# Feeding the edge gathers of the GNN phase: index source, completion semaphores, and the release of gather slots on the sync and GPSIMD queues

A Trainium2 kernel in raw Bass, reviewed for correctness before it was run.

## The reference

~~~python
import numpy as np
import jax
import jax.numpy as jnp
def _softmax(x, axis=-1):
    return jax.nn.softmax(x, axis=axis)
def _gelu(x):
    return jax.nn.gelu(x, approximate=True)
def _silu(x):
    return jax.nn.silu(x)
def _sigmoid(x):
    return jax.nn.sigmoid(x)
def _layernorm(x, axis=-1, eps=1e-05):
    m = jnp.mean(x, axis=axis, keepdims=True)
    v = jnp.var(x, axis=axis, keepdims=True)
    return (x - m) / jnp.sqrt(v + eps)
def _scatter_add(tgt, idx, src, axis=0):
    return tgt.at[idx].add(src)
def _segment_sum(src, seg, n):
    return jax.ops.segment_sum(src, seg, n)
kernel_name = 'mk_gps_d1_gnn_r8_43831c'
def setup_inputs(seed: int=0):
    np.random.seed(seed)
    _w = jnp.asarray
    def _rec_inputs():
        import jax
        import jax.numpy as jnp
        _gk = jax.random.key(seed)
        x = -0.0002117 + 1 * jax.random.normal(jax.random.fold_in(_gk, 1), (6250, 256), jnp.float32)
        src = jax.random.randint(jax.random.fold_in(_gk, 2), (100000,), 0, 6250, jnp.int32)
        dst = jnp.minimum((6250 * jax.random.uniform(jax.random.fold_in(_gk, 3), (100000,)) ** 2.0).astype(jnp.int32), 49999)
        _o = jnp.argsort(dst, stable=True)
        src = src[_o]
        dst = dst[_o]
        return (x, src, dst)
    x, src, dst = _rec_inputs()
    def _L0_gnn_setup():
        import jax, jax.numpy as jnp
        import numpy as np
        N_NODES = 12500
        N_EDGES = 400000
        D_IN = 256
        D_OUT = 256
        key = jax.random.key(seed)
        k1, k2, k3, k4 = jax.random.split(key, 4)
        x = jax.random.normal(k1, (N_NODES, D_IN), dtype=jnp.float32)
        W = jax.random.normal(k2, (D_OUT, D_IN), dtype=jnp.float32) / np.sqrt(D_IN).astype(np.float32)
        bias = jnp.zeros((D_OUT,), dtype=jnp.float32)
        rows = jax.random.randint(k3, (N_EDGES,), 0, N_NODES, dtype=jnp.int32)
        cols = jax.random.randint(k4, (N_EDGES,), 0, N_NODES, dtype=jnp.int32)
        return {'x': x, 'W': W, 'bias': bias, 'rows': rows, 'cols': cols}
    _L0_gnn_all = _L0_gnn_setup()
    _L0_gnn_in = {k: v for k, v in _L0_gnn_all.items() if k in ('W', 'bias')}
    del _L0_gnn_all
    def _L0_mix_setup():
        import jax, jax.numpy as jnp
        import numpy as np
        B, N, C, H = (8, 2048, 256, 8)
        D = C // H
        GH = C // 4
        key = jax.random.key(seed)
        ks = jax.random.split(key, 6)
        s = 0.02
        return {'x': jax.random.normal(ks[0], (B, N, C), dtype=jnp.float32), 'Wqkv': jax.random.normal(ks[1], (C, 3 * C), dtype=jnp.float32) * s, 'Wproj': jax.random.normal(ks[2], (C, C), dtype=jnp.float32) * s, 'bproj': jnp.zeros((C,), dtype=jnp.float32), 'ln_g': jnp.ones((C,), dtype=jnp.float32), 'ln_b': jnp.zeros((C,), dtype=jnp.float32), 'Wg1': jax.random.normal(ks[3], (C, GH), dtype=jnp.float32) * s, 'bg1': jnp.zeros((GH,), dtype=jnp.float32), 'Wg2': jax.random.normal(ks[4], (GH, C), dtype=jnp.float32) * s, 'bg2': jnp.zeros((C,), dtype=jnp.float32)}
    _L0_mix_all = _L0_mix_setup()
    _L0_mix_in = {k: v for k, v in _L0_mix_all.items() if k in ('Wqkv', 'Wproj', 'bproj', 'ln_g', 'ln_b', 'Wg1', 'bg1', 'Wg2', 'bg2')}
    del _L0_mix_all
    def _L0_ffn_setup():
        import jax, jax.numpy as jnp
        import numpy as np
        B, S, D = (8, 512, 256)
        H = 4 * D
        CAPACITY = 0.5
        key = jax.random.key(seed)
        ks = jax.random.split(key, 6)
        x = jax.random.normal(ks[0], (B, S, D), dtype=jnp.float32)
        attention_mask = jnp.zeros((B, 1, 1, S), dtype=jnp.float32)
        wr = jax.random.normal(ks[1], (D, 1), dtype=jnp.float32) * 0.02
        br = jnp.zeros((1,), dtype=jnp.float32)
        w1 = jax.random.normal(ks[2], (D, H), dtype=jnp.float32) * 0.02
        b1 = jnp.zeros((H,), dtype=jnp.float32)
        w2 = jax.random.normal(ks[3], (H, D), dtype=jnp.float32) * 0.02
        b2 = jnp.zeros((D,), dtype=jnp.float32)
        return {'x': x, 'attention_mask': attention_mask, 'wr': wr, 'br': br, 'w1': w1, 'b1': b1, 'w2': w2, 'b2': b2}
    _L0_ffn_all = _L0_ffn_setup()
    _L0_ffn_in = {k: v for k, v in _L0_ffn_all.items() if k in ('attention_mask', 'wr', 'br', 'w1', 'b1', 'w2', 'b2')}
    del _L0_ffn_all
    return {'x': x, 'src': src, 'dst': dst, 'L0_gnn_W': _L0_gnn_in['W'], 'L0_gnn_bias': _L0_gnn_in['bias'], 'L0_mix_Wqkv': _L0_mix_in['Wqkv'], 'L0_mix_Wproj': _L0_mix_in['Wproj'], 'L0_mix_bproj': _L0_mix_in['bproj'], 'L0_mix_ln_g': _L0_mix_in['ln_g'], 'L0_mix_ln_b': _L0_mix_in['ln_b'], 'L0_mix_Wg1': _L0_mix_in['Wg1'], 'L0_mix_bg1': _L0_mix_in['bg1'], 'L0_mix_Wg2': _L0_mix_in['Wg2'], 'L0_mix_bg2': _L0_mix_in['bg2'], 'L0_ffn_attention_mask': _L0_ffn_in['attention_mask'], 'L0_ffn_wr': _L0_ffn_in['wr'], 'L0_ffn_br': _L0_ffn_in['br'], 'L0_ffn_w1': _L0_ffn_in['w1'], 'L0_ffn_b1': _L0_ffn_in['b1'], 'L0_ffn_w2': _L0_ffn_in['w2'], 'L0_ffn_b2': _L0_ffn_in['b2']}
def reference(x, src, dst, L0_gnn_W, L0_gnn_bias, L0_mix_Wqkv, L0_mix_Wproj, L0_mix_bproj, L0_mix_ln_g, L0_mix_ln_b, L0_mix_Wg1, L0_mix_bg1, L0_mix_Wg2, L0_mix_bg2, L0_ffn_attention_mask, L0_ffn_wr, L0_ffn_br, L0_ffn_w1, L0_ffn_b1, L0_ffn_w2, L0_ffn_b2):
    import jax
    import jax.numpy as jnp
    def _L0_gnn_ref(x, W, bias, rows, cols):
        import jax, jax.numpy as jnp
        import numpy as np
        N_NODES = 12500
        N_EDGES = 400000
        D_IN = 256
        D_OUT = 256
        n = x.shape[0]
        h = x @ W.T + bias
        deg = jax.ops.segment_sum(jnp.ones(rows.shape, x.dtype), rows, num_segments=n)
        norm = jax.lax.rsqrt(1.0 + deg)[:, None]
        h = norm * h
        agg = jax.ops.segment_sum(h[cols], rows, num_segments=n)
        h = agg + h
        return norm * h
    def _L0_mix_ref(x, Wqkv, Wproj, bproj, ln_g, ln_b, Wg1, bg1, Wg2, bg2):
        import jax, jax.numpy as jnp
        import numpy as np
        B, N, C, H = (8, 2048, 256, 8)
        D = C // H
        GH = C // 4
        b, n, c = x.shape
        h, d = (H, D)
        qkv = (x @ Wqkv).reshape(b, n, 3, h, d)
        q, k, v = (qkv[:, :, 0], qkv[:, :, 1], qkv[:, :, 2])
        k = jax.nn.softmax(k, axis=1)
        context = jnp.einsum('bnhd,bnhv->bhdv', k, v)
        out = jnp.einsum('bnhd,bhdv->bnhv', q, context).reshape(b, n, c)
        mu = jnp.mean(x, axis=-1, keepdims=True)
        var = jnp.var(x, axis=-1, keepdims=True)
        xn = (x - mu) * jax.lax.rsqrt(var + 1e-05) * ln_g + ln_b
        hgate = jax.nn.gelu(xn @ Wg1 + bg1, approximate=False)
        gate = jax.nn.sigmoid(hgate @ Wg2 + bg2)
        return out * gate @ Wproj + bproj
    def _L0_ffn_ref(x, attention_mask, wr, br, w1, b1, w2, b2):
        import jax, jax.numpy as jnp
        import numpy as np
        B, S, D = (8, 512, 256)
        H = 4 * D
        CAPACITY = 0.5
        b, s, d = x.shape
        weights = (jnp.einsum('bsd,do->bso', x, wr) + br)[..., 0]
        k = max(1, int(CAPACITY * s))
        kk = k - 1 if k > 1 else 1
        _, idx = jax.lax.top_k(weights, k)
        sel_idx = idx[:, :kk]
        sel = jnp.take_along_axis(x, sel_idx[:, :, None], axis=1)
        h = jax.nn.gelu(jnp.einsum('bkd,dh->bkh', sel, w1) + b1)
        y = jnp.einsum('bkh,hd->bkd', h, w2) + b2
        w_sel = jnp.take_along_axis(weights, sel_idx, axis=1)
        y = y * w_sel[..., None]
        batch_idx = jnp.arange(b)[:, None]
        processed = jnp.zeros_like(x).at[batch_idx, sel_idx].set(y)
        return processed + x
    xn = _layernorm(x, axis=-1)
    x = x + _L0_gnn_ref(xn, L0_gnn_W, L0_gnn_bias, src, dst) + _L0_mix_ref(xn[None], L0_mix_Wqkv, L0_mix_Wproj, L0_mix_bproj, L0_mix_ln_g, L0_mix_ln_b, L0_mix_Wg1, L0_mix_bg1, L0_mix_Wg2, L0_mix_bg2)[0]
    x = x + _L0_ffn_ref(_layernorm(x, axis=-1)[None], L0_ffn_attention_mask, L0_ffn_wr, L0_ffn_br, L0_ffn_w1, L0_ffn_b1, L0_ffn_w2, L0_ffn_b2)[0]
    return x
_drawn_inputs = setup_inputs
def setup_inputs(seed=0):
    import zlib
    import numpy as np
    out = dict(_drawn_inputs(seed))
    spreads = {'L0_gnn_bias': (0.0, 0.8),
     'L0_mix_bproj': (0.0, 0.8),
     'L0_mix_ln_g': (1.0, 0.6),
     'L0_mix_ln_b': (0.0, 0.8),
     'L0_mix_bg1': (0.0, 0.8),
     'L0_mix_bg2': (0.0, 0.8),
     'L0_ffn_b1': (0.0, 0.8),
     'L0_ffn_b2': (0.0, 0.8)}
    factors = {'L0_mix_Wqkv': 8.0,
     'L0_mix_Wproj': 8.0,
     'L0_mix_Wg1': 8.0,
     'L0_mix_Wg2': 8.0,
     'L0_ffn_wr': 3.987,
     'L0_ffn_w1': 5.309,
     'L0_ffn_w2': 4.958,
     'L0_gnn_W': 2.818}
    for name, (base, spread) in spreads.items():
        noise = np.random.default_rng([zlib.crc32(name.encode()), seed]).standard_normal(out[name].shape)
        drawn = base * np.exp(spread * noise) if base else spread * noise
        out[name] = jnp.asarray(drawn.astype(out[name].dtype))
    for name, factor in factors.items():
        out[name] = (out[name] * factor).astype(out[name].dtype)
    return out
~~~

## The kernel before

This version passed the check below.

Parts that the change does not touch are left out, as marked.

~~~python
import itertools
import struct
from contextlib import ExitStack, contextmanager
import concourse.bass as bass
from concourse import mybir
F32 = mybir.dt.float32
BF16 = mybir.dt.bfloat16
F16 = mybir.dt.float16
I32 = mybir.dt.int32
ALU = mybir.AluOpType
ACT = mybir.ActivationFunctionType
AX = mybir.AxisListType
NODES, C, EDGES = 6250, 256, 100000
P = 125
NW = NODES // P
NPAIR = NW // 2
EP, GROUPS, LANES = 128, 4, 32
EW = EDGES // EP
SPARE = (EDGES - EP * EW) // GROUPS
EC = 800
assert EP * EW + GROUPS * SPARE == EDGES and SPARE <= LANES and EW < EC
GH = C // 4
HID = 4 * C
HC = HID // 128
KEEP = NODES // 2 - 1
EPS = 1e-5
TILE = 128
COLS = 1024
LOGF = 10
NB = 34
GROUP = 2
GEDGE = GROUP * TILE
ROUND = NB // GROUP
HOTS = 8
NOH = HOTS * GROUP
NBLK = (EDGES + GEDGE - 1) // GEDGE
NROUND = NBLK // ROUND
assert NROUND * ROUND == NBLK
PAD_ROW = NODES + 3 * NW - 1
LAG = 3
NXR = 4
DUE_MAX = 32000
LEVELS_IN_GROUP = 5
STAY_TURNED = 4
HAND = COLS // GROUPS
HCH = 200
NHIST = EC // HCH
RUN = 4
COLBITS, ROWBITS = 13, 7
NOROW, NOWIN, BASE = 127, 63, 0x20000000
EMPTY = struct.unpack("<f", struct.pack("<I", BASE | NOWIN << COLBITS + ROWBITS | NOROW << COLBITS))[0]
PART = 2 * C
NEWTON = 3
TOP = 15
NPARTS = 3
DIGIT = 3
LEVELS = (1 << DIGIT) - 1
LOW = 17
COARSE = 6
STEPS = 3, 6
SEARCH = sum(STEPS)
IDX_PARTS = ((0, 4), (4, 8), (8, 12), (12, ROUND))
NB_KT = 2
PEEK_FROM, PEEK, PEEK_LEAD = 10, 12, -15
KMAX_AT = PEEK * (NPAIR - 1 - PEEK_FROM) + 16
HELD = 24
HIST_AT = (2, 11, 20)
WSS_AT = 2
KEYS_AT = 47
FIRST_LANES = (NB + LANES - 1) // LANES
USED_LANES = (NBLK * GROUP + LANES - 1) // LANES
MAINS_FIRST = (8, 16)
LEADS = (2, 12, 17, 22, 26)
XCH = 10
NXL = NW // XCH
EARLY = 768
KT_BANK = (4, 5)
EARLY_LOG = 8
SPRAY = 112
SPILL = 4
def gps_layer(nc, x, src, dst, W, bias, Wqkv, Wproj, bproj, ln_g, ln_b, Wg1, bg1, Wg2, bg2,
              wr, br, w1, b1, w2, b2, out):
    table = nc.dram_tensor("table", (NODES, PART), F16, kind="Internal").ap()
    ctx = ExitStack()
    with ctx:
        def sb(name, shape, dt=F32):
            return ctx.enter_context(nc.sbuf_tensor(name, shape, dt))
        def sem(name):
            return ctx.enter_context(nc.semaphore(name))
        bank = [ctx.enter_context(nc.psum_tensor(f"bank{i}", [128, 512], F32)) for i in range(8)]
        big_t = sb("big_t", [128, NW, C])
        big_g = sb("big_g", [128, NW, C])
        xnT = big_t[:, :, 0:2 * P].rearrange("p w (c n) -> p w c n", c=2)
        y_all = big_t[0:P, :, :]
        hot_row = big_t[0:EP, :, :].rearrange("p w c -> p (w c)").bitcast(BF16)[:, 0:128 * HCH] \
            .rearrange("p (b r j) -> p b r j", r=128, j=RUN)
        keyA = sb("keyA", [128, COLS])
        keyB = sb("keyB", [128, COLS])
        col_of = sb("col_of", [128, COLS], I32)
        row_of = sb("row_of", [128, COLS])
        e_int = keyB[0:EP, 0:EC].bitcast(I32)
        gath = sb("gath", [128, NB, PART], F16)
        qkv = gath[:, NB - 6:NB, :].rearrange("p s c -> p (s c)").bitcast(F32).rearrange("p (c n) -> p c n", c=2)
        gath_flat = gath[0:EP, :, :].rearrange("p s c -> p (s c)").bitcast(BF16)
        hot_win = gath_flat[:, 0:NW * HCH].rearrange("p (b w j) -> p b w j", w=NW, j=RUN)
        onehot = sb("onehot", [128, NOH, 128], BF16)
        onehot_g = onehot[:, :, :].rearrange("p (g u) r -> p g (u r)", u=GROUP)
        gath_g = gath[:, :, :].rearrange("p (g u) c -> p g (u c)", u=GROUP)
        idx_stage = sb("idx_stage", [128, NB], I32)
        tile_keys = keyB
        ranked_keys, dealt_keys = keyB, keyA
        tiles_below = tile_keys[:, 800:800 + 2 * (NW - 1)].rearrange("p (a w) -> p a w", a=2)
        row_b = onehot[0:EP, :, :].rearrange("p a b -> p (a b)")[:, 0:EC]
        win_b = onehot[0:EP, :, :].rearrange("p a b -> p (a b)")[:, 1024:1024 + EC]
        spent_all = onehot[:, :, :].rearrange("p a b -> p (a b)").bitcast(F32)
        x_raw = spent_all[0:P, :].rearrange("p (n c) -> p n c", n=NXR)
        iota_i = row_of[:, 0:128].bitcast(I32)
        iota_f = sb("iota_f", [128, 128])
        iota_b = sb("iota_b", [128, 128], BF16)
        part_i = sb("part_i", [128, 1], I32)
        part_f = sb("part_f", [128, 1])
        sign_i = sb("sign_i", [128, 8], I32)
        sign_t = sb("sign_t", [128, 8], I32)
        sign = sb("sign", [128, 8])
        ident = sb("ident", [128, 128])
        ident_b = sb("ident_b", [128, 128], BF16)
        lower = sb("lower", [128, 128])
        heads = sb("heads", [128, 128])
        ones = sb("ones", [128, 256])
        zeros_b = sb("zeros_b", [128, 264], BF16)
        zeros = zeros_b[:, :].bitcast(F32)
        W_in = sb("W_in", [128, 2, C])
        b_col = sb("b_col", [128, 2])
        wss = sb("wss", [128, 2])
        wsc = sb("wsc", [128, 2])
        wun = sb("wun", [128, 2])
        unscale = sb("unscale", [P, C])
        WT = sb("WT", [128, 2, C])
# ... lines 139 to 169 left out
        lane_i = sb("lane_i", [128, 1], I32)
        visits_due = sb("visits_due", [128, ROUND], I32)
        minus_row = sb("minus_row", [128, NW])
        block_no = sb("block_no", [128, ROUND])
        part_no = sb("part_no", [128, 1])
        xn = sb("xn", [P, 2, C])
        h_s = sb("h_s", [P, 2, C])
        parts = sb("parts", [P, NPARTS, 2, C], F16)
        gate_tmp = sb("gate_tmp", [128, NBLK])
        hg = gate_tmp[0:P, 2 * P:2 * P + 2 * GH].rearrange("p (j n) -> p j n", j=2)
        due_row = gate_tmp[0:1, :].bitcast(I32)
        table_of = sb("table_of", [P, 1])
        hgT = gate_tmp[0:GH + 1, 0:2 * P].rearrange("p (j n) -> p j n", j=2)
# ... lines 183 to 207 left out
        x1 = keyA[0:P, 1 * C:2 * C]
        z = keyA[0:P, 2 * C:3 * C]
        zw = keyA[0:P, 3 * C:4 * C]
        zT = vv_all[:, :, :].rearrange("p a n -> p (a n)")[:, 0:2 * P].rearrange("p (c n) -> p c n", c=2)
        hid = keyB[:, 0:HC * P].rearrange("p (k n) -> p k n", k=HC)
        mv2 = sb("mv2", [P, 2])
        rs2 = sb("rs2", [P, 3])
        wz = sb("wz", [P, NW])
        spent = spent_all[0:P, :]
        sel_i = spent[:, 0:NW].bitcast(I32)
        sel_m = spent[:, NW:2 * NW].bitcast(I32)
        half_k = spent[:, 2 * NW:4 * NW].rearrange("p (a w) -> p a w", a=2)
        mask = spent[:, 4 * NW:7 * NW].rearrange("p (a w) -> p a w", a=3)
        scr = spent[:, 11 * NW:(11 + LEVELS) * NW].rearrange("p (a w) -> p a w", a=LEVELS)
        csum = sb("csum", [P, LEVELS + 1], BF16)
        gsum = sb("gsum", [P, 1])
        eqsum = sb("eqsum", [P, 1])
        thr = sb("thr", [P, 2])
        want = sb("want", [P, 2])
        tmp1 = nwt[:, 0, 0:LEVELS]
        above = nwt[:, 1, 0:LEVELS + 1]
        coef = spent[:, 10 * NW:11 * NW]
        names = ("edges wload wmain const const2 wtp wev hotr hist stats normd rowsh wss wsc diag nwt bn bna bg1 kps cntp chain "
                 "counted tabs final issued outs xn tp hid main hgv gtp ghT gps gate hev split xstore "
                 "moved kT kmaxd cntd kmt kmx kmr kv ekv xnr ctxp sumcp sumtp sumtc vdone ctxn wqcp wqcd pads ranked dealt oh arrived visits freed due duerow selfused "
                 "op og pp xb xm sum xh low x1 st nt zed ge zwt ztp zT hp gelu yp yv base halves csum").split()
        s = {n: sem("s_" + n) for n in names}
        s_slot = [sem(f"s_slot{j}") for j in range(NB)]
        s_xr = [sem(f"s_xr{j}") for j in range(NXR)]
        s_hself = [sem(f"s_hself{j}") for j in range(2)]
        s_xt = [sem(f"s_xt{j}") for j in range(2)]
        s_tab = [sem(f"s_tab{j}") for j in range(NPARTS)]
        s_idx = [sem(f"s_idx{j}") for j in range(len(IDX_PARTS))]
        s_x = [sem(f"s_in{j}") for j in range(NXL)]
        def tab_landed(m, n):
            return 32 * len(range(n, m, NPARTS))
        block = ctx.enter_context(nc.Block())
        src_v, dst_v = (of[0:EP * EW].rearrange("(p j) -> p j", p=EP) for of in (src, dst))
        src_s, dst_s = (of[EP * EW:EDGES].rearrange("(p a) -> p a", a=1) for of in (src, dst))
        held = [of[:, :, :].rearrange("p a c -> p (a c)") for of in (w1_sb, w2_sb)]
        held_at = (NW * HCH // 2 + 63) // 64 * 64
        held.append(gath[:, :, :].rearrange("p s c -> p (s c)").bitcast(F32)[:, held_at:held_at + 8 * 2 * P])
        assert held_at + 8 * 2 * P <= (NB - 6) * C
        def turned_x(m, ahead=1):
            n = ahead * 2 * P
            if m < HELD:
                flat = held[m // 8][:, m % 8 * 2 * P:m % 8 * 2 * P + n]
                return flat.rearrange("p (w c n) -> p w c n", w=ahead, c=2)
            return xnT[:, m:m + ahead, :, :]
        x_v = x.rearrange("(p w) c -> p w c", w=NW)
        out_v = out.rearrange("(p w) c -> p w c", w=NW)
        tab_v = table.rearrange("(p w) c -> p w c", w=NW)
        out_groups = [(0, 2), (2, 5)] + [(g * 5, g * 5 + 5) for g in range(1, 9)] + [(45, 48), (48, 50)]
        row_parts = ((0, SPRAY), (SPRAY, P))
        hands = [(c, lo, hi) for c in range(1, GROUPS) for lo, hi in ((0, EP - c * LANES), (EP - c * LANES, EP))]
        def at_head(eng, first, end):
            return nc.Fori(first, end, engines=(eng.engine,), head_slot={eng.engine: 0})
        @contextmanager
        def counted(eng, name, first, end):
            count = eng.alloc_register(name)
            eng.reg_mov(count, first)
            nc.br(name + "_loop", engines=(eng.engine,))
            with nc.body(name + "_loop", valid_engines=(eng.engine,)):
                q = eng.snap(count, min_val=0, max_val=NBLK - 1)
                eng.reg_add(count, count, 1)
                yield q, count
                eng.br_lt(count, end, on_true=name + "_loop", on_false=name + "_end")
            nc.switch_bb(name + "_end")
        @block.sync
        def _(sp):
            halves = ((0, SPRAY), (SPRAY, P))
            for lo, hi in ((0, SPRAY), (SPRAY, EP)):
                sp.dma_start(e_int[lo:hi, 0:EW], src_v[lo:hi, :]).then_inc(s["edges"], 16)
            for lo, hi in ((0, SPRAY), (SPRAY, EP)):
                sp.dma_start(col_of[lo:hi, 0:EW], dst_v[lo:hi, :]).then_inc(s["edges"], 16)
            sp.wait_ge(s["pads"], 2)
            for to, of in ((e_int, src_s), (col_of, dst_s)):
                sp.dma_start(to[0:EP:EP // (GROUPS * SPARE), EW:EW + 1], of).then_inc(s["edges"], 16)
            for q in range(NXL):
# ... lines 287 to 296 left out
            for to, of in late:
                sp.dma_start(to, of).then_inc(s["wload"], 16)
            with nc.allow_non_contiguous_dma(reason="a short vector onto partitions"):
                sp.dma_start(b1_sb[:, :], b1.rearrange("(c p) -> p c", p=128)).then_inc(s["wload"], 16)
            sp.wait_ge(s["hist"], NHIST + 1)
            sp.wait_ge(s["xstore"], HELD)
            for n in range(HELD // 8):
                sp.dma_start(big_t[:, n * 8:(n + 1) * 8, 0:2 * P],
                             held[n][:, 0:8 * 2 * P].rearrange("p (w c) -> p w c", w=8)).then_inc(s["moved"], 16)
            sp.wait_ge(s["moved"], 16 * (HELD // 8))
            sp.wait_ge(s["kT"], HELD // 2)
            sp.dma_start(w1_sb[:, :, :], w1.rearrange("(c p) n -> p c n", p=128)).then_inc(s["wload"], 16)
            sp.dma_start(w2_sb[:, :, :], w2.rearrange("(c p) n -> p c n", p=128)).then_inc(s["wload"], 16)
            sp.wait_ge(s["ranked"], 1)
            for c, lo, hi in hands:
                to = (lo + c * LANES) % EP
                sp.dma_start(dealt_keys[to:to + hi - lo, c * HAND:(c + 1) * HAND],
                             ranked_keys[lo:hi, c * HAND:(c + 1) * HAND]).then_inc(s["dealt"], 16)
            def table_rows(m):
                n = m % NPARTS
                sp.wait_ge(s["split"], m + 1)
                for lo, hi in row_parts:
                    sp.dma_start(tab_v[lo:hi, m, :], parts[lo:hi, n, :, :].rearrange("p a c -> p (a c)")).then_inc(s_tab[n], 16)
            for m in range(NW):
                table_rows(m)
            sp.wait_ge(s["tabs"], 1)
            sp.sem_inc(s["freed"], ROUND - LAG)
            def indices(i, part):
                lo, hi = IDX_PARTS[part]
                sp.dma_start(idx_stage[:, lo * GROUP:hi * GROUP],
                             col_of[:, bass.ds(i * NB + lo * GROUP, (hi - lo) * GROUP)]).then_inc(s_idx[part], 16)
            def landed(i, k):
                for j in range(k * GROUP, (k + 1) * GROUP):
                    sp.wait_ge(s_slot[j], i * 16 + 16)
                sp.sem_inc(s["arrived"], 1)
                due = sp.value_load(due_row[0:1, bass.ds(i * ROUND + k, 1)], min_val=1, max_val=DUE_MAX)
                sp.wait_ge(s["visits"], due)
                sp.sem_inc(s["freed"], 1)
            for part in range(len(IDX_PARTS)):
                indices(0, part)
            sp.wait_ge(s["due"], 1)
            sp.wait_ge(s["gate"], NW)
            sp.dma_start(due_row[0:1, :].rearrange("a (i k) -> a i k", k=ROUND), visits_due[0:NROUND, :]).then_inc(s["duerow"], 16)
            sp.wait_ge(s["tabs"], 2)
            sp.wait_ge(s["duerow"], 16)
            with at_head(nc.sync, 0, NROUND - 1) as i:
                for part, (lo, hi) in enumerate(IDX_PARTS):
                    for k in range(lo, hi):
                        landed(i, k)
                    indices(i + 1, part)
            for k in range(ROUND):
                landed(NROUND - 1, k)
            for lo, hi in out_groups:
                sp.wait_ge(s["final"], hi)
                sp.dma_start(out_v[0:SPRAY, lo:hi, :], big_g[0:SPRAY, lo:hi, :]).then_inc(s["outs"], 16)
            sp.wait_ge(s["outs"], 2 * 16 * len(out_groups))
        @block.gpsimd
        def _(g):
            g.iota(iota_i[:, :], pattern=[[1, 128]], base=0, channel_multiplier=0).then_inc(s["const"], 1)
            g.iota(part_i[:, :], pattern=[[0, 1]], base=0, channel_multiplier=1).then_inc(s["const"], 1)
            g.memset(ident[:, :], 0.0).then_inc(s["const"], 1)
            g.memset(ones[:, :], 1.0).then_inc(s["const"], 1)
            g.memset(zeros[:, :], 0.0).then_inc(s["const"], 1)
            g.memset(vv_all[:, :, C:C + 1], 1.0).then_inc(s["const"], 1)
            g.wait_ge(s["const"], 6)
            g.affine_select(out=ident[:, :], in_=ident[:, :], compare_op=ALU.not_equal, fill=1.0, base=0,
                            pattern=[[-1, 128]], channel_multiplier=1).then_inc(s["const2"], 1)
            g.affine_select(out=lower[:, :], in_=ones[:, 0:128], compare_op=ALU.is_gt, fill=0.0, base=0,
                            pattern=[[1, 128]], channel_multiplier=-1).then_inc(s["const2"], 1)
            g.affine_select(out=heads[:, :], in_=ones[:, 0:128], compare_op=ALU.is_ge, fill=0.0, base=0,
                            pattern=[[-32, 4], [0, 32]], channel_multiplier=1).then_inc(s["const2"], 1)
            g.wait_ge(s["const2"], 3)
            g.affine_select(out=heads[:, :], in_=heads[:, :], compare_op=ALU.is_ge, fill=0.0, base=31,
                            pattern=[[32, 4], [0, 32]], channel_multiplier=-1).then_inc(s["const2"], 1)
            g.tensor_copy(ident_b[:, :], ident[:, :]).then_inc(s["const2"], 1)
            g.wait_ge(s["const2"], 5)
            g.wait_ge(s["wsc"], 1)
            for o in range(2):
                g.tensor_scalar(diag[:, o, :], ident[:, :], wun[:, o:o + 1], None, ALU.mult).then_inc(s["diag"], 1)
                g.tensor_scalar(diag[:, 2 + o, :], ident[:, :], b_col[:, o:o + 1], None, ALU.mult).then_inc(s["diag"], 1)
            for m in range(NW):
                j, n = m % 2, m % NPARTS
                g.wait_ge(s["hev"], m + 1)
                g.tensor_tensor(parts[:, n, 1, :], h_s[:, j, :], parts[:, n, 0, :], ALU.subtract).then_inc(s["split"], 1)
            for n in range(NPARTS):
                g.wait_ge(s_tab[n], tab_landed(NW, n))
            g.wait_ge(s["tabs"], 1)
            with at_head(nc.gpsimd, 0, NROUND) as i:
                for part, (lo, hi) in enumerate(IDX_PARTS):
                    g.wait_ge(s_idx[part], i * 16 + 16)
                    for k in range(lo, hi):
                        if k == ROUND - 6 // GROUP:
                            g.wait_ge(s["vdone"], 1)
                        g.wait_ge(s["freed"], i * ROUND + (k + 1))
                        g.sem_inc(s["issued"], 1)
                        for j in range(k * GROUP, (k + 1) * GROUP):
                            g.indirect_dma_start(
                                out=gath[:, j, :], out_offset=None, in_=table[:, :],
                                in_offset=bass.IndirectOffsetOnAxis(ap=idx_stage[:, j:j + 1],
                                                                    axis=0)).then_inc(s_slot[j], 16)
        @block.scalar
        def _(a):
            for n, free in (("zT", 1), ("gelu", 1)):
                a.sem_inc(s[n], free)
            first = [
                (W_in[:, :, :], W.rearrange("(o p) i -> p o i", p=128)),
                (qkv[:, :, :], Wqkv.rearrange("(c p) n -> p c n", p=128)),
                (Wg1_in[:, :, :], Wg1.rearrange("(c p) n -> p c n", p=128)),
                (Wg2_b[0:GH, :], Wg2),
                (Wg2_b[GH:GH + 1, :], bg2.rearrange("(a n) -> a n", a=1)),
            ]
            for to, of in first:
                a.dma_start(to, of).then_inc(s["wmain"], 16)
            with nc.allow_non_contiguous_dma(reason="two short vectors onto partitions"):
                a.dma_start(lng[:, :], ln_g.rearrange("(c p) -> p c", p=128)).then_inc(s["wmain"], 16)
                a.dma_start(lnb[:, :], ln_b.rearrange("(c p) -> p c", p=128)).then_inc(s["wmain"], 16)
                a.dma_start(b_col[:, :], bias.rearrange("(c p) -> p c", p=128)).then_inc(s["wmain"], 16)
                a.dma_start(bg1_t[:, :], bg1.rearrange("(p a) -> p a", a=1)).then_inc(s["wmain"], 16)
            def unused(of):
                return of[:, :, :].rearrange("p a c -> p (a c)").bitcast(BF16).rearrange("p (a c) -> p a c", a=SPILL)
            for q in range(NXL):
                a.wait_ge(s_x[q], 32)
                for w in range(q * XCH, (q + 1) * XCH):
                    if w >= SPILL:
                        a.wait_ge(s["bn"], w - SPILL + 1)
                    a.activation(unused(xn)[:, w % SPILL, :], big_g[0:P, w, :], ACT.Identity, scale=-1.0 / C,
                                 accum_out=mean_n[:, w:w + 1]).then_inc(s["bn"], 1)
# ... lines 424 to 514 left out
            for m in range(NW):
                exponents(m)
                if m and m + NXR - 1 < NW:
                    x_rows(m + NXR - 1)
                for n in range(MAINS_FIRST[1] + 2 * m, MAINS_FIRST[1] + 2 * m + 2):
# ... lines 520 to 528 left out
            def loads(m, j):
                a.wait_ge(s["selfused"], m + 1)
                a.dma_start(hself[:, j, :], tab_v[:, bass.ds(m, 1), :].rearrange("p a c -> p (a c)")).then_inc(s_hself[j], 16)
                a.wait_ge(s["xm"], m + 1)
                a.dma_start(xt[:, j, :], x_v[:, bass.ds(m, 1), :].rearrange("p a c -> p (a c)")).then_inc(s_xt[j], 16)
            def hidden(m):
                a.wait_ge(s["ztp"], m + 2)
# ... lines 536 to 543 left out
            def window(w, j, first=False, last=False):
# ... lines 545 to 547 left out
                a.wait_ge(s["x1"], w + 1)
                a.activation(low[:, :], bank[0][0:P, C:2 * C], ACT.Identity, scale=norm[:, bass.ds(w, 1)]).then_inc(s["low"], 1)
                if not first:
                    hidden(w - 1)
# ... lines 552 to 554 left out
            window(0, 0, first=True)
            with at_head(nc.scalar, 0, NPAIR - 1) as i:
                window(i * 2 + 1, 1)
                window(i * 2 + 2, 0)
# ... lines 559 to 564 left out
        def _(t):
            for n, free in (("selfused", 2), ("visits", HOTS), ("op", 1), ("pp", 1), ("ztp", 1), ("yp", 1)):
                t.sem_inc(s[n], free)
            t.wait_ge(s["const2"], 5)
            t.matmul(bank[3][:, 0:NW], ident_b[:, :], zeros_b[:, 0:NW], start=True, stop=False, skip_group_check=True)
# ... lines 570 to 704 left out
            for half in range(2):
                for c in range(2):
                    last = t.matmul(bank[5][:, half * 128:(half + 1) * 128], key_sums_t[:, c, half * 128:(half + 1) * 128],
                                    qkv[:, c, 2 * C + half * 128:2 * C + (half + 1) * 128], start=c == 0, stop=c == 1)
            last.then_inc(s["vdone"], 1)
            loops = itertools.count()
            def sums(w, j, nth):
                first = t.value_load(first_block[0:1, bass.ds(w, 1)], min_val=0, max_val=NBLK - 1)
                end = t.value_load(end_block[0:1, bass.ds(w, 1)], min_val=1, max_val=NBLK)
                before = t.value_load(made_row[0:1, bass.ds(w, 1)], min_val=1, max_val=DUE_MAX)
                t.wait_ge(s_hself[j], nth * 16 + 16)
                t.wait_ge(s["x1"], w + 1)
                t.matmul(bank[0][:, 0:PART], ident_b[0:P, :], hself[:, j, :],
                         start=True, stop=False, skip_group_check=True).then_inc(s["selfused"], 1)
                with counted(t, f"sums{next(loops)}", first, end) as (q, upto):
                    made = q + before
                    for value in (made, q % ROUND, made % HOTS):
                        t.compute_val(value)
                    t.wait_ge(s["arrived"], upto)
                    slots, hot_slots = bass.ds(q % ROUND, 1), bass.ds(made % HOTS, 1)
                    for u in range(GROUP):
                        last = t.matmul(bank[0][:, 0:PART],
                                        onehot_g[:, hot_slots, u * 128:(u + 1) * 128].rearrange("p a r -> p (a r)"),
                                        gath_g[:, slots, u * PART:(u + 1) * PART].rearrange("p a c -> p (a c)"),
                                        start=False, stop=False, skip_group_check=True)
                        if u == 0:
                            last.wait_op(s["oh"], t.lower_val(made), "sem-ge")
                    last.then_inc(s["visits"], 1)
                t.matmul(bank[0][:, 0:8], ident_b[:, :], zeros_b[:, 0:8],
                         start=False, stop=True, skip_group_check=True).then_inc(s["sum"], 1)
            def attention(m):
                t.wait_ge(s["og"], m + 1)
                for half in range(2):
                    for c in range(2):
                        last = t.matmul(bank[1][:, half * P:(half + 1) * P], Wqc[:, c, half * 128:(half + 1) * 128],
                                        xnT[:, bass.ds(m, 1), c, :].rearrange("p a n -> p (a n)"), start=c == 0, stop=c == 1)
                last.then_inc(s["op"], 1)
            def project(m):
# ... lines 743 to 787 left out
            t.wait_ge(s["wload"], 16 * 8)
            t.wait_ge(s["due"], 1)
            t.wait_ge(s["hev"], NW)
            sums(0, 0, 0)
# ... lines 792 to 802 left out
            window(0, 0, 0, first=True)
            with t.Fori(0, NPAIR - 1) as i:
                window(i * 2 + 1, 1, i)
                window(i * 2 + 2, 0, i + 1)
# ... lines 807 to 820 left out
        def _(v):
# ... lines 822 to 826 left out
            nc.vector.memset(e_int[:, EW:EC], PAD_ROW).then_inc(s["pads"], 1)
            nc.vector.memset(col_of[:, EW:EC], 0).then_inc(s["pads"], 1)
            v.wait_ge(s["const"], 6)
            step(nc.vector.memset(hgT[GH:GH + 1, :, :], 1.0))
# ... lines 831 to 833 left out
            step(nc.vector.tensor_scalar(minus_row[:, :], iota_f[:, 0:NW], -float(1 << ROWBITS), None, ALU.mult))
            step(nc.vector.tensor_scalar(part_no[:, :], part_f[:, :], float(ROUND), -float(LAG), ALU.mult, ALU.add))
            step(nc.vector.tensor_scalar(block_no[:, :], iota_f[:, 0:ROUND], part_no[:, :], None, ALU.add))
            step(nc.vector.memset(ones_b[:, :], 1.0))
            step(nc.vector.memset(rows_b[:, :], 0.0))
            step(nc.vector.memset(rows_h[:, :], 0.0))
            step(nc.vector.tensor_scalar(sign_t[:, :], iota_f[:, 0:8], -1.0, 0.0, ALU.add, ALU.max))
            step(nc.vector.tensor_scalar(lane_i[:, :], part_i[:, :], LANES - 1, None, ALU.bitwise_and))
            step(nc.vector.tensor_tensor(sign_i[:, :], lane_i[:, :].to_broadcast([128, 8]), sign_t[:, :], ALU.logical_shift_right))
            step(nc.vector.tensor_scalar(sign_t[:, :], sign_i[:, :], 1, None, ALU.logical_shift_right))
# ... lines 844 to 891 left out
            step(nc.vector.tensor_tensor(e_int, e_int, row_i, ALU.bitwise_or))
            step(nc.vector.tensor_tensor(keyA[0:EP, 0:EC].bitcast(I32), e_int, col_of[0:EP, 0:EC], ALU.bitwise_or))
            cur = [keyA, keyB]
            stages = [0]
# ... lines 896 to 902 left out
            def exchange(lo_in, hi_in, lo_out, hi_out, quarters=4, open_keys=True):
# ... lines 904 to 908 left out
                if open_keys:
                    before = stages[0]
                    stages[0] += quarters
                    if peeks[0] < NPAIR and stages[0] >= PEEK * (peeks[0] - PEEK_FROM) - PEEK_LEAD:
                        peek()
                        if peeks[0] == NPAIR:
# ... lines 915 to 917 left out
                    if before < KMAX_AT <= stages[0]:
                        split_row(rows_b, "kmx", 1)
                        v.sem_inc(s["kmr"], 1)
            def distance(d):
                a, b = (k[:, :].rearrange("p (n two d) -> p n two d", two=2, d=d) for k in cur)
# ... lines 923 to 926 left out
            def turn_lanes(m):
                lanes = cur[0][:, :].rearrange("p (n l) -> p n l", l=min(2 << m, LANES))[:, :, (1 << m) // 2:min(3 << m, 2 * LANES) // 2]
                step(nc.vector.tensor_scalar(lanes, lanes, -1.0, None, ALU.mult))
            def local_stage(k, e, lo, hi, open_keys=True):
# ... lines 931 to 961 left out
            def statistics():
# ... lines 963 to 971 left out
                step(nc.vector.tensor_tensor(nmr[:, :], mean_n[:, :], rstd[:, :], ALU.mult))
                v.sem_inc(s["stats"], 1)
                step(nc.vector.tensor_tensor(nwt[:, 0, :], var[:, :], rstd[:, :], ALU.mult))
                step(nc.vector.tensor_tensor(nwt[:, 0, :], nwt[:, 0, :], rstd[:, :], ALU.mult))
                step(nc.vector.tensor_scalar(nwt[:, 0, :], nwt[:, 0, :], EPS, None, ALU.add))
                inverse_sqrt(r2[:, :], nwt[:, 0, :], nwt[:, 1, :])
                v.sem_inc(s["stats"], 1)
            histogram(1, between=((P // 2, statistics),))
            lead(LEADS[0], LEADS[0] + 5)
# ... lines 981 to 992 left out
            few = [(k, e) for k, e in early if 1 << k <= EC - EARLY]
            assert len(few) % 2 == 1 and cur[0] is keyA
            for k, e in few:
                local_stage(k, e, EARLY, EC, open_keys=False)
# ... lines 997 to 999 left out
            cur.reverse()
            upper = local[len(early):]
            for k, e in upper[:-1]:
                local_stage(k, e, 0, COLS)
# ... lines 1004 to 1006 left out
            exchange(by_four[:, :, 0, :], by_four[:, :, 1, :], by_hand[:, :, 0, :], by_hand[:, :, 1, :])
            assert cur[0] is ranked_keys and cur[1] is dealt_keys
            v.sem_inc(s["ranked"], 1)
            step(nc.vector.tensor_copy(dealt_keys[:, 0:HAND], ranked_keys[:, 0:HAND]))
            v.wait_ge(s["hist"], NHIST + 1)
# ... lines 1012 to 1014 left out
            inverse_sqrt(norm[:, :], nwt[:, 0, :], nwt[:, 1, :])
            v.sem_inc(s["normd"], 1)
            peek()
            split_row(rows_h, "wtp", 1)
            v.sem_inc(s["rowsh"], 1)
            peek()
            v.wait_ge(s["dealt"], 16 * len(hands))
            cur.reverse()
            for k, e in upper:
                local_stage(k, e, 0, COLS)
            for m in range(1, LEVELS_IN_GROUP + 1):
# ... lines 1026 to 1032 left out
                for e in range(LOGF - 1, (4 if m >= STAY_TURNED else -1), -1):
                    distance(1 << e)
            assert peeks[0] == NPAIR and stages[0] > KMAX_AT
            assert cur[0] is tile_keys
            other = cur[1]
            keys_t = tile_keys[:, :].bitcast(I32).rearrange("q (f l) -> q l f", l=LANES)
            col_t = col_of[:, :].rearrange("q (l f) -> q l f", f=LANES)
            other_t = other[:, :].bitcast(I32).rearrange("q (l f) -> q l f", f=LANES)
            for lo, hi in ((0, FIRST_LANES), (FIRST_LANES, USED_LANES)):
                nc.vector.tensor_scalar(col_t[:, lo:hi, :], keys_t[:, lo:hi, :], (1 << COLBITS) - 1, None,
                                        ALU.bitwise_and).then_inc(s["tabs"], 1)
            step(nc.vector.tensor_scalar(other_t[:, 0:USED_LANES, :], keys_t[:, 0:USED_LANES, :], COLBITS,
                                         (1 << ROWBITS + 6) - 1, ALU.logical_shift_right, ALU.bitwise_and))
            nc.vector.tensor_copy(row_of[:, 0:USED_LANES * LANES],
                                  other[:, 0:USED_LANES * LANES].bitcast(I32)).then_inc(s["tabs"], 1)
            v.wait_ge(s["tabs"], 3)
            step(nc.vector.transpose(other[:, :], tile_keys[:, :]))
            ends_of = tile_keys[:, 904:904 + 2 * LANES].rearrange("p (a f) -> p a f", a=2)
            below = tile_keys[:, 0:(NW - 1) * LANES // 2].bitcast(BF16).rearrange("p (w f) -> p w f", f=LANES)
            for n, side in ((0, ALU.max), (1, ALU.min)):
                step(nc.vector.tensor_reduce(ends_of[:, n, :], other[:, :].rearrange("p (f l) -> p f l", l=LANES), AX.X, side))
# ... lines 1054 to 1093 left out
            nc.vector.scalar_tensor_tensor(visits_due[0:LANES, :], sums_due, float(1 + HOTS), block_no[0:LANES, :],
                                           ALU.add, ALU.add).then_inc(s["due"], 1)
            v.wait_ge(s["due"], 1)
            for n in ("x1", "og", "yv"):
                v.sem_inc(s[n], 1)
# ... lines 1099 to 1105 left out
            def hots(m, bounds):
                first, end, before = bounds
                row_base = minus_row[:, bass.ds(m, 1)]
                with counted(v, f"hots{next(loops)}", first, end) as (q, upto):
                    made = q + before
                    for value in (made, made % HOTS, q * GROUP):
                        v.compute_val(value)
                    v.wait_ge(s["visits"], made)
                    slots = bass.ds(made % HOTS, 1)
                    for u in range(GROUP):
# ... lines 1116 to 1134 left out
            def normed(w):
# ... lines 1136 to 1162 left out
                for n, op in enumerate(ops):
                    op().then_inc(s["nt"], 1)
                    v.wait_ge(s["nt"], w * len(ops) + (n + 1))
                v.wait_ge(s["ztp"], w + 1)
                nc.vector.tensor_scalar(z[:, :], x1[:, :], mv2[:, 0:1], root, ALU.subtract, ALU.mult).then_inc(s["zed"], 1)
# ... lines 1168 to 1190 left out
            v.wait_ge(s["wload"], 16 * 8)
            v.wait_ge(s["vdone"], 1)
            for half in range(2):
                step(nc.vector.reciprocal(rden[:, half:half + 1], bank[6 + half][:, C:C + 1]))
# ... lines 1195 to 1235 left out
            counts = 1
            def raised(part, bit):
                step(nc.vector.scalar_tensor_tensor(thr[:, part:part + 1], above[:, LEVELS:LEVELS + 1], float(1 << bit),
                                                    thr[:, part:part + 1], ALU.mult, ALU.add))
# ... lines 1240 to 1290 left out
_INS = ["x", "src", "dst", "L0_gnn_W", "L0_gnn_bias", "L0_mix_Wqkv", "L0_mix_Wproj", "L0_mix_bproj", "L0_mix_ln_g",
        "L0_mix_ln_b", "L0_mix_Wg1", "L0_mix_bg1", "L0_mix_Wg2", "L0_mix_bg2", "L0_ffn_wr", "L0_ffn_br",
        "L0_ffn_w1", "L0_ffn_b1", "L0_ffn_w2", "L0_ffn_b2"]
def kernel(**inputs):
# ... lines 1295 to 1300 left out
    for name in _INS:
        a = _np.ascontiguousarray(inputs[name])
        arrays[f"in_{name}"] = a
        args.append(nc.dram_tensor(f"in_{name}", a.shape, _mybir.dt.from_np(a.dtype), kind="ExternalInput").ap())
    args.append(nc.dram_tensor("out_0", (NODES, C), _mybir.dt.float32, kind="ExternalOutput").ap())
# ... lines 1306 to 1309 left out
~~~

## The change

The gathers now take their row indices straight from `col_of`, so the staging tensor `idx_stage`, its DMAs and its semaphores go away. Both tiles of a block signal one semaphore, `s_block[q % ROUND]`, in place of one semaphore per slot. The sync and GPSIMD loops are unrolled over all `NBLK` blocks. The sync engine checks visits and hands slots back four at a time, which shortens the per-block work on both queues.

~~~diff
--- before.py
+++ after.py
@@ -58,9 +58,9 @@
 LOW = 17
 COARSE = 6
 STEPS = 3, 6
 SEARCH = sum(STEPS)
-IDX_PARTS = ((0, 4), (4, 8), (8, 12), (12, ROUND))
+FREED_BY = 4
 NB_KT = 2
 PEEK_FROM, PEEK, PEEK_LEAD = 10, 12, -15
 KMAX_AT = PEEK * (NPAIR - 1 - PEEK_FROM) + 16
 HELD = 24
@@ -105,9 +105,8 @@
         hot_win = gath_flat[:, 0:NW * HCH].rearrange("p (b w j) -> p b w j", w=NW, j=RUN)
         onehot = sb("onehot", [128, NOH, 128], BF16)
         onehot_g = onehot[:, :, :].rearrange("p (g u) r -> p g (u r)", u=GROUP)
         gath_g = gath[:, :, :].rearrange("p (g u) c -> p g (u c)", u=GROUP)
-        idx_stage = sb("idx_stage", [128, NB], I32)
         tile_keys = keyB
         ranked_keys, dealt_keys = keyB, keyA
         tiles_below = tile_keys[:, 800:800 + 2 * (NW - 1)].rearrange("p (a w) -> p a w", a=2)
         row_b = onehot[0:EP, :, :].rearrange("p a b -> p (a b)")[:, 0:EC]
@@ -231,14 +230,13 @@
                  "counted tabs final issued outs xn tp hid main hgv gtp ghT gps gate hev split xstore "
                  "moved kT kmaxd cntd kmt kmx kmr kv ekv xnr ctxp sumcp sumtp sumtc vdone ctxn wqcp wqcd pads ranked dealt oh arrived visits freed due duerow selfused "
                  "op og pp xb xm sum xh low x1 st nt zed ge zwt ztp zT hp gelu yp yv base halves csum").split()
         s = {n: sem("s_" + n) for n in names}
-        s_slot = [sem(f"s_slot{j}") for j in range(NB)]
+        s_block = [sem(f"s_block{k}") for k in range(ROUND)]
         s_xr = [sem(f"s_xr{j}") for j in range(NXR)]
         s_hself = [sem(f"s_hself{j}") for j in range(2)]
         s_xt = [sem(f"s_xt{j}") for j in range(2)]
         s_tab = [sem(f"s_tab{j}") for j in range(NPARTS)]
-        s_idx = [sem(f"s_idx{j}") for j in range(len(IDX_PARTS))]
         s_x = [sem(f"s_in{j}") for j in range(NXL)]
         def tab_landed(m, n):
             return 32 * len(range(n, m, NPARTS))
         block = ctx.enter_context(nc.Block())
@@ -320,33 +318,19 @@
             for m in range(NW):
                 table_rows(m)
             sp.wait_ge(s["tabs"], 1)
             sp.sem_inc(s["freed"], ROUND - LAG)
-            def indices(i, part):
-                lo, hi = IDX_PARTS[part]
-                sp.dma_start(idx_stage[:, lo * GROUP:hi * GROUP],
-                             col_of[:, bass.ds(i * NB + lo * GROUP, (hi - lo) * GROUP)]).then_inc(s_idx[part], 16)
-            def landed(i, k):
-                for j in range(k * GROUP, (k + 1) * GROUP):
-                    sp.wait_ge(s_slot[j], i * 16 + 16)
-                sp.sem_inc(s["arrived"], 1)
-                due = sp.value_load(due_row[0:1, bass.ds(i * ROUND + k, 1)], min_val=1, max_val=DUE_MAX)
-                sp.wait_ge(s["visits"], due)
-                sp.sem_inc(s["freed"], 1)
-            for part in range(len(IDX_PARTS)):
-                indices(0, part)
             sp.wait_ge(s["due"], 1)
             sp.wait_ge(s["gate"], NW)
             sp.dma_start(due_row[0:1, :].rearrange("a (i k) -> a i k", k=ROUND), visits_due[0:NROUND, :]).then_inc(s["duerow"], 16)
-            sp.wait_ge(s["tabs"], 2)
             sp.wait_ge(s["duerow"], 16)
-            with at_head(nc.sync, 0, NROUND - 1) as i:
-                for part, (lo, hi) in enumerate(IDX_PARTS):
-                    for k in range(lo, hi):
-                        landed(i, k)
-                    indices(i + 1, part)
-            for k in range(ROUND):
-                landed(NROUND - 1, k)
+            for q in range(NBLK):
+                sp.wait_ge(s_block[q % ROUND], 16 * GROUP * (q // ROUND + 1))
+                sp.sem_inc(s["arrived"], 1)
+                if q % FREED_BY == FREED_BY - 1 and q < NBLK - ROUND + LAG + FREED_BY:
+                    due = sp.value_load(due_row[0:1, q:q + 1], min_val=1, max_val=DUE_MAX)
+                    sp.wait_ge(s["visits"], due)
+                    sp.sem_inc(s["freed"], FREED_BY)
             for lo, hi in out_groups:
                 sp.wait_ge(s["final"], hi)
                 sp.dma_start(out_v[0:SPRAY, lo:hi, :], big_g[0:SPRAY, lo:hi, :]).then_inc(s["outs"], 16)
             sp.wait_ge(s["outs"], 2 * 16 * len(out_groups))
@@ -380,21 +364,19 @@
                 g.tensor_tensor(parts[:, n, 1, :], h_s[:, j, :], parts[:, n, 0, :], ALU.subtract).then_inc(s["split"], 1)
             for n in range(NPARTS):
                 g.wait_ge(s_tab[n], tab_landed(NW, n))
             g.wait_ge(s["tabs"], 1)
-            with at_head(nc.gpsimd, 0, NROUND) as i:
-                for part, (lo, hi) in enumerate(IDX_PARTS):
-                    g.wait_ge(s_idx[part], i * 16 + 16)
-                    for k in range(lo, hi):
-                        if k == ROUND - 6 // GROUP:
-                            g.wait_ge(s["vdone"], 1)
-                        g.wait_ge(s["freed"], i * ROUND + (k + 1))
-                        g.sem_inc(s["issued"], 1)
-                        for j in range(k * GROUP, (k + 1) * GROUP):
-                            g.indirect_dma_start(
-                                out=gath[:, j, :], out_offset=None, in_=table[:, :],
-                                in_offset=bass.IndirectOffsetOnAxis(ap=idx_stage[:, j:j + 1],
-                                                                    axis=0)).then_inc(s_slot[j], 16)
+            for q in range(NBLK):
+                if q * GROUP == FIRST_LANES * LANES:
+                    g.wait_ge(s["tabs"], 2)
+                if q == ROUND - 6 // GROUP:
+                    g.wait_ge(s["vdone"], 1)
+                g.wait_ge(s["freed"], q + 1)
+                for tile in range(q * GROUP, (q + 1) * GROUP):
+                    g.indirect_dma_start(
+                        out=gath[:, tile % NB, :], out_offset=None, in_=table[:, :],
+                        in_offset=bass.IndirectOffsetOnAxis(ap=col_of[:, tile:tile + 1],
+                                                            axis=0)).then_inc(s_block[q % ROUND], 16)
         @block.scalar
         def _(a):
             for n, free in (("zT", 1), ("gelu", 1)):
                 a.sem_inc(s[n], free)
~~~

## The check

The check is the build for the chip, then a run in the instruction-level simulator with its race detector on. The run must end, and the outputs must be finite and agree with the reference within bounds. The ways it can end:

A. it passes
B. a data race: two accesses to the same memory (SBUF, PSUM or DRAM) that nothing orders, a PSUM bank conflict among them
C. a semaphore race: a wait that different increments can meet, or an increment or clear that is not ordered with a wait and can change what the wait sees
D. deadlock or hang: instructions wait on each other for ever, whether the build finds the cycle, the simulator stops, or the run times out
E. NaN or inf turns up in an output or on the way
F. wrong values: finite, but they differ from the reference by more than the check allows
G. a read of memory that was never written or still holds another tile's data, or an access out of bounds
H. the build refuses the kernel: no space, an operand or instruction that the hardware rules do not allow, or a check of the builder such as low-precision accumulation
I. the chip stops the program with an error

## The review, before the run

**Constants.** `NBLK` = 391, `ROUND` = 17, `NROUND` = 23 and `NB` = 34, so there are 782 tiles. `FIRST_LANES` = 2 and `USED_LANES` = 25.

**Slot reuse in `gath` (highest risk).** Block q writes slots 2q % 34 and (2q+1) % 34, last held by block q−17.
- `due_row[q]` is built from `block_no`, which is q − `LAG`, so it covers the last visit to block q−3.
- At q = 4m+3 the wait covers block 4m, after which `freed` is 14 + 4(m+1) = 4m+18.
- `g.wait_ge(s["freed"], q + 1)` then admits blocks up to 4m+17, whose slots belonged to block 4m or earlier.
- The first case is q = 3: block 0 is done, `freed` is 18, and block 17 is admitted. The bound is exact, with no block too many.

**End of the release sequence.** The guard is q < 391 − 17 + 3 + 4 = 381, so the last release is q = 379 (m = 94). That makes `freed` 394, and block 390 needs 391. Stopping one release earlier would leave 390 and hang, so the guard is just sufficient.

**Progress.** When sync waits for block q between 4m+4 and 4m+7, blocks up to 4m+17 are already admitted. At each visits wait `arrived` is q+1, as in the old code. Batching adds no cycle.

**`s_block` counts.** Two gathers add 16 each, and the wait is `16 * GROUP * (q // ROUND + 1)`, that is 32 per round. The page "DMA: Bandwidth & Descriptors" of the Trainium skill warns that DMAs sharing a semaphore can satisfy a partial count. Here the wait needs every increment of both gathers. Block q+17 needs `freed` ≥ q+18, which sync posts only after passing index q+3, so no later increment can stand in.

**Index reads from `col_of`.** The two DVE writes cover columns 0–63 (`tabs` 1) and 64–799 (`tabs` 2).
- GPSIMD waits for `tabs` ≥ 1 before the loop. It waits for ≥ 2 when `q * GROUP == FIRST_LANES * LANES`, which is 2q = 64 and holds exactly at q = 32.
- The largest tile is 781, inside 800. The concurrent second write touches other columns.
- The old staging DMAs read `col_of` until the last round, so a late overwrite in unshown code is unlikely.
- The offset operand is still [128, 1] int32.

**`qkv` alias.** Slots 28–33 first belong to blocks 14–16. The `vdone` wait at q = 14 comes before them, and once is enough because the semaphore never falls.

**Other aliases of `gath`.** The initial `sem_inc(s["freed"], ROUND - LAG)` follows sync's waits on `hist`, `moved`, `kT` and `tabs`. GPSIMD inherits that order through `freed`, so losing `s_idx` removes no needed edge. The `s_tab` waits for the DRAM table remain.

**`due_row`.** It is loaded after `due` and `gate`, and `duerow` is awaited before the first `value_load`. Static index q matches the `(i k)` layout. The last index read is 379 of 391.

**PE side.** PE reads `gath` after `arrived` ≥ q+1, and sync still posts one increment per block.

**Numerics.** Tiles, indices and accumulation order are unchanged.

**Least trusted places.**
- `g.sem_inc(s["issued"], 1)` is gone while the name stays in the semaphore list. No shown line waits on it, but a wait in an unshown part could hang.
- The unrolled sync code makes 95 `value_load` calls instead of 34 in the program text. If registers were not reused by lifetime, the build would refuse. Each value is dead after its wait, so reuse is easy.
- Any other use of `idx_stage`, `s_slot` or `IDX_PARTS` would fail at build. None is visible.

Chances: A 83%, B 2%, C 3%, D 5%, E 0.5%, F 1%, G 1%, H 4%, I 0.5%.

Forecast: A

## The result

The version passed the check. It also gave the right result on a Trainium2 chip.

## Why

The sizes give `NBLK` = 391, `ROUND` = 17, `NB` = 34 and 782 tiles. The riskiest places are worked out below from the code. No variant with a part changed was run, so every "would have" below is not run.

**Release of gather slots.** Sync starts `freed` at `ROUND - LAG` = 14 and adds `FREED_BY` = 4 at q = 3, 7, 11 and so on.
- At q = 4m+3 it has loaded `due_row[0:1, q:q+1]` and waited on `visits`. `freed` then stands at 4m+18.
- `g.wait_ge(s["freed"], q + 1)` admits blocks up to 4m+17. Block 4m+17 takes the slots of block 4m, which is block q−3 for the q just waited on.
- The old code, after the same q, had also raised `freed` to q+15, on the same `due` entry. At each release the new code therefore allows exactly what the old one did; between releases it allows less.
- Adding 4 after waiting on the first entry of a batch, instead of the last, would have admitted gathers over slots that PE could still be reading.

**Progress under batching.** The first release is at q = 3, and blocks 0 to 13 are admitted from the start. In general a batch of up to 14 keeps going. With 15, sync would wait for block 14 before its first release, while GPSIMD waited for that release before issuing block 14.

**The end of the releases.** The guard `q < NBLK - ROUND + LAG + FREED_BY` is q < 381. The last release is at q = 379, the 95th, and brings `freed` to 14 + 380 = 394.
- Block 390 needs 391.
- One release fewer gives 390. GPSIMD would then stand at its `freed` wait, just before the gathers of block 390. Sync, past its last release, would stand at the `s_block` wait for that same block. Neither would move.

**One semaphore for two gathers.** The Trainium skill's page "DMA: Bandwidth & Descriptors" says that DMAs in flight on one semaphore can fill a partial count between them. Here sync waits for `16 * GROUP * (q // ROUND + 1)`, which needs all 32 increments of the block.
- Block q+17, the next user of that semaphore, needs `freed` ≥ q+18. Sync posts that only at index q+3 or later, after its own wait for q. No foreign increment can meet the wait.
- A wait for 16 per round could have passed with parts of both tiles still missing.

**Indices straight from `col_of`.** The vector engine writes columns 0–63, then 64–799, with one `tabs` increment each. GPSIMD waits for 1 before the loop and for 2 when `q * GROUP == FIRST_LANES * LANES`, which is q = 32, the first block that reads column 64.
- The test is an equality and works because `GROUP` divides 64. A group size that skipped over 64 would have dropped the wait. In this code `freed` would still have carried the order: the first 14 blocks read columns below 28, sync's first release follows its `due` wait, and the vector engine posts `due` after waiting for `tabs` 3.

**The alias with `qkv`.** It lies in slots 28–33, first written by blocks 14–16. The `vdone` wait at `q == ROUND - 6 // GROUP` is q = 14.

**The dropped `issued` increment.** The run ended, so no wait needs the dropped increments.

The evidence does not settle how much time the change saves. It also does not show how `sums_due` is computed; the argument rests on the old version having passed with the same `due_row` values.

## On a chip

The values in a simulator pass come from the orders in which its own model lands the DMAs, while on the chip up to 16 engines finish each gather independently, as the skill page on DMA states. The full-count wait closes that in the code, and the chip run gave the right result; whether other inputs or landing orders were tried is not shown.

## The review in hindsight

The forecast was right. The deciding step was the `freed` arithmetic: "`freed` is 14 + 4(m+1) = 4m+18", set against the `q + 1` wait, together with the count at the end, where "the last release is q = 379" and 394 covers the 391 needed. The `s_block` step also did real work: it showed that block q+17 cannot add to the semaphore before sync has passed its wait for q.

One step was left at likelihood. On a late overwrite of `col_of`, the review said the old staging DMAs read it "until the last round" and called trouble "unlikely". The old last staging read was issued after block 373 had landed. The new gathers of block 390 need the release at q = 379, so `col_of` must now stay intact somewhat longer. The shown lines contain no later writer, and the run settled the point for this kernel.

The doubt over 95 `value_load` calls did not come true, since the build accepted them.

## What to carry to other kernels

When credits are handed back in batches, check three numbers: that the batch waits on its last member's condition, that the starting credit reaches the first release, and that the final total covers the last consumer. When several DMAs share a completion semaphore, wait for the full sum, and show that no later increment can stand in for a counted one, here because the next user of the semaphore cannot start before that wait has passed. When a staging copy is removed, check that each ordering it carried still reaches the direct reader, here through the `tabs` waits and through `freed`, and that the source stays unchanged until the last direct read.
